# Bidirectional state-space layer with GELU, ternary feed-forward and layer norm

A Trainium2 kernel in raw Bass, and a series of changes to it. Each change is traced through the code, then its result is given.

The kernel handles four sequences of 2048 rows in chunks of `T` = 512; `steps` issues four steps for batch 0, a loop over batches 1 to 3, and four closing steps, so the output of one batch overlaps the input side of the next. The PE projects `x`, split into `x_hi` and `x_lo`, into `pu`; DVE rotates by the phase tables, scans with the decay `rho` and rotates back into `st_f` and `st_b`. The PE then multiplies by `ct` into `py`, DVE adds the skip term, ACT applies GELU, the Pool sums into `s`, and the PE transposes `s` and multiplies it by the centred ternary weights `wc` before DVE and ACT normalise and store. During batch 0 the Pool builds `ternary` in `w`, the PE puts its row means in `py[:, 1, :]`, ACT copies them to `means`, and the Pool's `centre_setup` subtracts them into `wc`. Every engine runs its own queue, and counted semaphores alone order one engine against another.

## The inputs

The reference program's inputs, by name, type and shape:

~~~text
L0_attn_x: float32 [4, 2048, 512]
L0_attn_fwd_log_real: float32 [128]
L0_attn_fwd_imag: float32 [128]
L0_attn_fwd_B_real: float32 [128, 512]
L0_attn_fwd_B_imag: float32 [128, 512]
L0_attn_fwd_C_real: float32 [512, 128]
L0_attn_fwd_C_imag: float32 [512, 128]
L0_attn_fwd_D: float32 [512]
L0_attn_fwd_log_Delta: float32 [128]
L0_attn_bwd_log_real: float32 [128]
L0_attn_bwd_imag: float32 [128]
L0_attn_bwd_B_real: float32 [128, 512]
L0_attn_bwd_B_imag: float32 [128, 512]
L0_attn_bwd_C_real: float32 [512, 128]
L0_attn_bwd_C_imag: float32 [512, 128]
L0_attn_bwd_D: float32 [512]
L0_attn_bwd_log_Delta: float32 [128]
L0_ffn_weight: float32 [512, 512]
~~~

## The kernel

This version passes the check below.

~~~python
import concourse.bass as bass
from concourse import mybir
from contextlib import ExitStack
import numpy as np
P = 128
NB, L, H = 4, 2048, 512
T = 512
NK = L // T
HB = H // P
TB = T // P
EPS = 1e-5
LAM_MIN = 1e-6
MAGIC = 12582912.0
TWO_PI = 2 * np.pi
PI_1 = float(np.float32(6.28125))
PI_2 = float(np.float32(TWO_PI - PI_1))
PI_3 = float(np.float32(TWO_PI - PI_1 - PI_2))
PI_DOWN = float(np.nextafter(np.float32(np.pi), np.float32(0)))
F_, B_ = 0, 1
def build(nc, x_d, bt_d, ct_d, wt_d, d_d, par_d, out_d):
    f32, f32r = mybir.dt.float32, mybir.dt.float32r
    ALU = mybir.AluOpType
    ACT = mybir.ActivationFunctionType
    AX = mybir.AxisListType.X
    ctx = ExitStack()
    with ctx:
        def sb(name, shape, dt=f32):
            return ctx.enter_context(nc.sbuf_tensor(name, [P] + shape, dt))
        def sem(name):
            return ctx.enter_context(nc.semaphore(name))
        x_a = sb("x_a", [HB, T])
        x_hi = sb("x_hi", [2, HB, T], f32r)
        x_lo = sb("x_lo", [2, HB, T], f32r)
        x_b = sb("x_b", [HB, T])
        bt_hi = sb("bt_hi", [HB, 4, P], f32r)
        bt_lo = sb("bt_lo", [HB, 4, P], f32r)
        ct = sb("ct", [4, H])
        wc = sb("wc", [HB, H], f32r)
        d_sb = sb("d_sb", [2, HB])
        tab_in = sb("tab_in", [2, 2, T])
        tab_out = sb("tab_out", [2, 2, T])
        v_f = sb("v_f", [NK, 2, T])
        st_b = sb("st_b", [NK, 2, T])
        v_b = sb("v_b", [2, T])
        z = sb("z", [2, T])
        st_f = sb("st_f", [2, T])
        prod = sb("prod", [2, 2, T])
        y = sb("y", [2 * HB, T])
        s = sb("s", [HB, T])
        s_hi = sb("s_hi", [HB, T], f32r)
        s_lo = sb("s_lo", [HB, T], f32r)
        s_t = sb("s_t", [2, H])
        w = sb("w", [TB, H])
        sums = sb("sums", [2, TB])
        stats = sb("stats", [TB, 6])
        mean_sum = sb("mean_sum", [TB])
        mean_gap = sb("mean_gap", [TB])
        sq_sum = sb("sq_sum", [TB])
        gap_sq = sb("gap_sq", [TB])
        mean_sq = sb("mean_sq", [TB])
        var_e = sb("var_e", [TB])
        neg_mean = sb("neg_mean", [TB])
        rstd = sb("rstd", [TB])
        shift = sb("shift", [TB])
        ident = sb("ident", [P])
        ones = sb("ones", [P])
        small = sb("small", [64])
        minus_half = sb("minus_half", [TB])
        rho = sb("rho", [2])
        scale = sb("scale", [1])
        pu = ctx.enter_context(nc.psum_tensor("pu", [P, 2, 2, T], f32))
        py = ctx.enter_context(nc.psum_tensor("py", [P, 4, T], f32))
        bt_loaded, ct_loaded, wt_loaded, par_loaded = map(sem, (
            "bt_loaded", "ct_loaded", "wt_loaded", "par_loaded"))
        consts_ready, ident_ready = sem("consts_ready"), sem("ident_ready")
        bt_hi_ready, bt_lo_ready = sem("bt_hi_ready"), sem("bt_lo_ready")
        ct_ready = sem("ct_ready")
        exps_ready, decay_ready, theta_ready = sem("exps_ready"), sem("decay_ready"), sem("theta_ready")
        first_sincos, modulus_ready, inverse_ready = map(sem, ("first_sincos", "modulus_ready", "inverse_ready"))
        gain_ready, table_products = sem("gain_ready"), sem("table_products")
        exponent_ready = sem("exponent_ready")
        phase_ready, sincos_ready = sem("phase_ready"), sem("sincos_ready")
        abs_sums, mean_abs, thresholds = sem("abs_sums"), sem("mean_abs"), sem("thresholds")
        ternary_ready, row_means, wc_ready = sem("ternary_ready"), sem("row_means"), sem("wc_ready")
        means_copied = sem("means_copied")
        setup_step, pool_step = sem("setup_step"), sem("pool_step")
        xa_loaded = sem("xa_loaded")
        x_hi_ready, x_lo_ready = sem("x_hi_ready"), sem("x_lo_ready")
        u_done = sem("u_done")
        in_products = sem("in_products")
        zb_ready, outb_products = sem("zb_ready"), sem("outb_products")
        rotated = sem("rotated")
        xb_loaded = sem("xb_loaded")
        zf_ready, outf_products = sem("zf_ready"), sem("outf_products")
        y_done, y_read = sem("y_done"), sem("y_read")
        gelu_ready, s_added = sem("gelu_ready"), sem("s_added")
        s_hi_ready, s_lo_ready = sem("s_hi_ready"), sem("s_lo_ready")
        t_done, t_copied, t_squared = sem("t_done"), sem("t_copied"), sem("t_squared")
        ff_done, w_ready = sem("ff_done"), sem("w_ready")
        stats_ready = sem("stats_ready")
        halves_read, gap_squared, sq_ready = sem("halves_read"), sem("gap_squared"), sem("sq_ready")
        var_ready, rstd_ready, shift_ready = sem("var_ready"), sem("rstd_ready"), sem("shift_ready")
        eps_var = sem("eps_var")
        final_ready, stored = sem("final_ready"), sem("stored")
        def first(b):
            return isinstance(b, int) and b == 0
        def last(b):
            return isinstance(b, int) and b == NB
        def chunk_a(b, k):
            return NK * b + k
        def chunk_b(b, k):
            return NK * (b - 1) + k
        def ahead(b, k):
            return last(b) and 0 < k < NK
        def outputs(b, k):
            here = range(HB if ahead(b, k) else 0, 2 * HB)
            return here, range(HB if ahead(b, k + 1) else 0)
        def following(b, k):
            return (b, k + 1) if k < NK - 1 else (b + 1, 0)
        def slot(b, pos):
            return pos + (b % 2) * (NK - 1 - 2 * pos)
        def rotations(b, k):
            if first(b):
                return 3 * k - 1 if k else 0
            begun = 3 * NK + 1 + 4 * NK * (b - 1)
            if last(b):
                return begun + k
            return begun + (4 * k - 1 if k else 0)
        def out_f_done(b, k):
            return rotations(b, k) + (3 if k == NK - 1 else 1 if last(b) or k == 0 else 2)
        def start(eng, *sems):
            for x in sems:
                eng.sem_inc(x, 16 if x is stored else 1)
        def steps(eng, step):
            for k in range(NK):
                step(0, k)
            with eng.Fori(1, NB) as b:
                for k in range(NK):
                    step(b, k)
            for k in range(NK):
                step(NB, k)
        bt_raw = s[:, :, :].rearrange("p h (c q) -> p h c q", c=4)
        wt_raw = y[:, 0:HB, :]
        ternary = w[:, :, :]
        phase = y[:, HB:2 * HB, :].rearrange("p (d c) t -> p d c t", d=2)
        means = y[:, HB, :]
        th_hi = sb("th_hi", [2], f32r)
        lam_re, is_small, keep, lam_im = small[:, 22:24], small[:, 24:26], small[:, 26:28], small[:, 28:30]
        modulus, temp = small[:, 30:32], small[:, 32:34]
        lr, li, gain = small[:, 34:36], small[:, 36:38], small[:, 48:52]
        block = ctx.enter_context(nc.Block())
        @block.sync
        def _(sp):
            sp.dma_start(small[:, 0:6], par_d).then_inc(par_loaded, 16)
            sp.dma_start(bt_raw, bt_d).then_inc(bt_loaded, 16)
            def load_a(b, k):
                if not (first(b) and k == 0):
                    sp.wait_ge(x_lo_ready, HB * chunk_a(b, k))
                sp.dma_start(x_a[:, :, :], x_d[bass.ds((NK * b) % (NK * NB) + (NK - 1 - k), 1)]
                             .rearrange("o p h t -> p (o h) t")).then_inc(xa_loaded, 16)
            load_a(0, 0)
            def step(b, k):
                if first(b) and k == 0:
                    sp.dma_start(wt_raw, wt_d).then_inc(wt_loaded, 16)
                    sp.dma_start(ct[:, :, :], ct_d).then_inc(ct_loaded, 16)
                    sp.dma_start(d_sb[:, :, :], d_d).then_inc(ct_loaded, 16)
                if not last(b):
                    load_a(*following(b, k))
                if first(b) and k == NK - 1:
                    sp.dma_start(x_b[:, :, :], x_d[0]).then_inc(xb_loaded, 16)
                if not first(b) and not (last(b) and k == NK - 1):
                    if last(b):
                        sp.wait_ge(y_read, 2 * HB * (chunk_b(b, k) + 1))
                    sp.wait_ge(s_added, 1 + 2 * HB * chunk_b(b, k) + (HB if last(b) else 2 * HB))
                    sp.dma_start(x_b[:, :, :], x_d[bass.ds(chunk_b(b, k) + 1, 1)]
                                 .rearrange("o p h t -> p (o h) t")).then_inc(xb_loaded, 16)
            steps(sp, step)
            sp.wait_ge(stored, 16 + 16 * (NB * NK + 1))
        @block.tensor
        def _(pe):
            start(pe, y_done, ff_done)
            def u_products(b, k, directions=(F_, B_)):
                for d in directions:
                    if not (first(b) and k == 0):
                        pe.wait_ge(rotated, rotations(b, k) - (k == 0 or d == F_))
                    if first(b) and k == 0 and d == F_:
                        pe.wait_ge(bt_hi_ready, 1)
                    for c in range(2):
                        for h in range(HB):
                            if d == 0 and c == 0:
                                pe.wait_ge(x_hi_ready, HB * chunk_a(b, k) + h + 1)
                            nc.tensor.matmul(pu[:, d, c, :], bt_hi[:, h, 2 * d + c, :], x_hi[:, k % 2, h, :],
                                             start=(h == 0), stop=False)
                    if first(b) and k == 0:
                        pe.wait_ge(bt_lo_ready, d + 1)
                    for c in range(2):
                        for h in range(HB):
                            nc.tensor.matmul(pu[:, d, c, :], bt_lo[:, h, 2 * d + c, :], x_hi[:, k % 2, h, :],
                                             start=False, stop=False)
                    for c in range(2):
                        for h in range(HB):
                            if d == 0 and c == 0:
                                pe.wait_ge(x_lo_ready, HB * chunk_a(b, k) + h + 1)
                            mm = nc.tensor.matmul(pu[:, d, c, :], bt_hi[:, h, 2 * d + c, :], x_lo[:, k % 2, h, :],
                                                  start=False, stop=(h == HB - 1))
                    mm.then_inc(u_done, 1)
            def y_products(b, k, directions=(F_, B_)):
                n = chunk_b(b, k)
                for d in directions:
                    if d == F_:
                        pe.wait_ge(rotated, rotations(b, k) - (0 if last(b) and k else 2))
                    elif k == 0:
                        pe.wait_ge(rotated, rotations(b, 0))
                    if d == B_ and ahead(b, k) and k > 1:
                        pe.wait_ge(y_read, 2 * HB * (n - 1) + HB)
                    for h in range(HB):
                        if d == B_ and ahead(b, k):
                            acc = pu[:, h // 2, h % 2, :]
                        else:
                            acc = py[:, h, :]
                            if d == F_ and h < 2:
                                pe.wait_ge(w_ready, 1 + TB * n - 1 + h)
                            elif d == F_:
                                pe.wait_ge(t_squared, 1 + TB * n - 3 + h)
                            else:
                                pe.wait_ge(y_read, 2 * HB * n + h + 1)
                        for c in range(2):
                            states = (st_f[:, c, :] if d == F_ else
                                      st_b[:, bass.ds(slot(b - 1, k), 1), c, :].rearrange("p o t -> p (o t)"))
                            mm = nc.tensor.matmul(acc, ct[:, 2 * d + c, P * h:P * h + P], states,
                                                  start=(c == 0), stop=(c == 1))
                        mm.then_inc(y_done, 1)
            def feed_forward(b, k):
                n = chunk_b(b, k)
                pe.wait_ge(y_read, 2 * HB * (n + 1))
                pe.wait_ge(s_added, 1 + 2 * HB * (n + 1))
                def transpose(t):
                    if t >= 2:
                        pe.wait_ge(t_squared, 1 + TB * n + t - 1)
                    for h in range(HB):
                        mm = nc.tensor.transpose(py[:, 2 + t % 2, P * h:P * h + P], s[:, h, P * t:P * t + P],
                                                 ident[:, :])
                    mm.then_inc(t_done, 1)
                def high(t):
                    if t >= 2:
                        pe.wait_ge(w_ready, 1 + TB * n + t - 1)
                    for h in range(HB):
                        nc.tensor.matmul(py[:, t % 2, :], s_hi[:, h, P * t:P * t + P], wc[:, h, :],
                                         start=(h == 0), stop=False)
                def low(t):
                    for h in range(HB):
                        if t == 0:
                            pe.wait_ge(s_lo_ready, HB * n + h + 1)
                        mm = nc.tensor.matmul(py[:, t % 2, :], s_lo[:, h, P * t:P * t + P], wc[:, h, :],
                                              start=False, stop=(h == HB - 1))
                    mm.then_inc(ff_done, 1)
                transpose(0)
                pe.wait_ge(s_hi_ready, HB * (n + 1))
                high(0)
                transpose(1)
                high(1)
                low(0)
                low(1)
                for t in range(2, TB):
                    transpose(t)
                    high(t)
                    low(t)
            def mean_setup():
                pe.wait_ge(abs_sums, 1)
                pe.wait_ge(consts_ready, 1)
                nc.tensor.matmul(py[:, 0, 0:1], ones[:, :], small[:, 40:41], start=True, stop=True)\
                  .then_inc(mean_abs, 1)
            def row_means_setup():
                pe.wait_ge(ternary_ready, 1)
                for h in range(HB):
                    mm = nc.tensor.matmul(py[:, 1, :], ones[:, :], ternary[:, h, :],
                                          start=(h == 0), stop=(h == HB - 1))
                mm.then_inc(row_means, 1)
            def step(b, k):
                if first(b):
                    u_products(b, k)
                elif last(b):
                    y_products(b, k, [F_] if ahead(b, k) else [F_, B_])
                    if ahead(b, k + 1):
                        y_products(b, k + 1, [B_])
                elif k < NK - 1:
                    y_products(b, k)
                    u_products(b, k)
                else:
                    u_products(b, k, [F_])
                    y_products(b, k)
                    u_products(b, k, [B_])
                if not first(b):
                    feed_forward(b, k)
                if first(b) and k == 0:
                    mean_setup()
                if first(b) and k == 2:
                    row_means_setup()
                if first(b) and k == 3:
                    pe.wait_ge(wc_ready, HB)
                    pe.wait_ge(ct_ready, 1)
                    pe.wait_ge(ident_ready, 2)
            steps(pe, step)
        @block.scalar
        def _(act):
            start(act, t_squared, stored)
            act.wait_ge(theta_ready, 1)
            nc.scalar.activation(small[:, 60:62], small[:, 56:58], ACT.Sin)
            nc.scalar.activation(small[:, 58:60], small[:, 62:64], ACT.Sin, scale=-1.0).then_inc(first_sincos, 1)
            act.wait_ge(bt_loaded, 16)
            nc.scalar.activation(bt_hi[:, :, :, :], bt_raw, ACT.Copy).then_inc(bt_hi_ready, 1)
            def tables_setup():
                for d in (F_, B_):
                    act.wait_ge(phase_ready, d + 1)
                    nc.scalar.activation(tab_out[:, d, 1, :], phase[:, d, 0, :], ACT.Sin)
                    nc.scalar.activation(tab_out[:, d, 0, :], phase[:, d, 1, :], ACT.Sin, scale=-1.0)\
                      .then_inc(sincos_ready, 1)
                    if d == F_:
                        act.wait_ge(gain_ready, 1)
                    act.wait_ge(sincos_ready, d + 1)
                    nc.scalar.activation(phase[:, d, 0, :], tab_out[:, d, 1, :], ACT.Identity, scale=gain[:, 2 + d:3 + d])
                    nc.scalar.activation(phase[:, d, 1, :], tab_out[:, d, 1, :], ACT.Identity, scale=gain[:, d:d + 1])\
                      .then_inc(table_products, 1)
            def weights_setup():
                act.wait_ge(wt_loaded, 16)
                nc.scalar.activation(ternary, wt_raw, ACT.Abs, accum_out=small[:, 40:41]).then_inc(abs_sums, 1)
                act.wait_ge(ct_loaded, 32)
                for c in (1, 3):
                    neg = nc.scalar.activation(ct[:, c, :], ct[:, c, :], ACT.Copy, scale=-1.0)
                neg.then_inc(ct_ready, 1)
            def x_high(b, k):
                if not (first(b) and k < 2):
                    act.wait_ge(u_done, 2 * (chunk_a(b, k) - 1))
                act.wait_ge(xa_loaded, 16 * (chunk_a(b, k) + 1))
                for h in range(HB):
                    nc.scalar.activation(x_hi[:, k % 2, h, :], x_a[:, h, :], ACT.Copy).then_inc(x_hi_ready, 1)
            def final(b, k):
                n = chunk_b(b, k)
                act.wait_ge(shift_ready, n + 1)
                halves = 2 if last(b) and k == NK - 1 else 1
                rows = TB // halves
                for i in range(halves):
                    ts = range(rows * i, rows * (i + 1))
                    for t in ts:
                        fin = nc.scalar.activation(w[:, t, :], w[:, t, :], ACT.Identity,
                                                   bias=shift[:, t:t + 1], scale=rstd[:, t:t + 1])
                    fin.then_inc(final_ready, 1)
                    act.wait_ge(final_ready, n + 1 + i)
                    act.dma_start(out_d[bass.ds(n, 1), P * ts[0]:P * (ts[-1] + 1), :]
                                  .rearrange("o (t p) h -> p (o t) h", p=P), w[:, ts[0]:ts[-1] + 1, :])\
                       .then_inc(stored, 16)
            x_high(0, 0)
            def step(b, k):
                if first(b) and k == 0:
                    tables_setup()
                if not first(b):
                    n = chunk_b(b, k)
                    def s_high(h):
                        act.wait_ge(s_added, 1 + 2 * HB * n + HB + h + 1)
                        nc.scalar.activation(s_hi[:, h, :], s[:, h, :], ACT.Copy).then_inc(s_hi_ready, 1)
                    def gelu(n, j):
                        act.wait_ge(y_read, 2 * HB * n + j + 1)
                        nc.scalar.activation(y[:, j, :], y[:, j, :], ACT.Gelu).then_inc(gelu_ready, 1)
                    here, early = outputs(b, k)
                    for j in here:
                        if k and j == (6 if last(b) else 0 if k == NK - 1 else 2):
                            final(b, k - 1)
                        gelu(n, j)
                        if j >= HB + 2:
                            s_high(j - HB - 2)
                    s_high(HB - 2)
                    s_high(HB - 1)
                if not last(b):
                    x_high(*following(b, k))
                if first(b) and k == 0:
                    weights_setup()
                if first(b) and k == NK - 1:
                    act.wait_ge(row_means, 1)
                    nc.scalar.activation(means, py[:, 1, :], ACT.Copy).then_inc(means_copied, 1)
                if not first(b):
                    for t in range(TB):
                        act.wait_ge(t_done, TB * n + t + 1)
                        act.wait_ge(w_ready, 1 + TB * n + max(t - 1, 0))
                        bank = py[:, 2 + t % 2, :]
                        nc.scalar.activation(s_t[:, t % 2, :], bank, ACT.Copy,
                                             accum_out=sums[:, 0, t:t + 1]).then_inc(t_copied, 1)
                        act.wait_ge(t_copied, TB * n + t + 1)
                        nc.scalar.activation(bank, bank, ACT.Square,
                                             accum_out=sums[:, 1, t:t + 1]).then_inc(t_squared, 1)
                    for j in early:
                        gelu(n + 1, j)
                    if k == NK - 1:
                        final(b, k)
            steps(act, step)
        @block.gpsimd
        def _(pool):
            start(pool, s_added)
            count = [0]
            def link(ins):
                count[0] += 1
                ins.then_inc(pool_step, 1)
                pool.wait_ge(pool_step, count[0])
            nc.gpsimd.memset(minus_half[:, :], -0.5)
            link(nc.gpsimd.memset(small[:, 44:48], float(np.e)))
            pool.wait_ge(par_loaded, 16)
            nc.gpsimd.tensor_tensor(small[:, 8:12], small[:, 44:48], small[:, 0:4], ALU.pow).then_inc(exps_ready, 1)
            nc.gpsimd.memset(ones[:, :], 1.0 / H).then_inc(consts_ready, 1)
            nc.gpsimd.memset(ident[:, :], 0.0).then_inc(ident_ready, 1)
            pool.wait_ge(ident_ready, 1)
            nc.gpsimd.affine_select(out=ident[:, :], in_=ident[:, :], compare_op=ALU.not_equal, fill=1.0,
                                    base=0, pattern=[[-1, P]], channel_multiplier=1).then_inc(ident_ready, 1)
            def tt(out, a, b_, op):
                link(nc.gpsimd.tensor_tensor(out, a, b_, op))
            def ts(out, a, s1, s2, op1, op2=None):
                link(nc.gpsimd.tensor_scalar(out, a, s1, s2, op1, op2) if op2 else
                     nc.gpsimd.tensor_scalar(out, a, s1, s2, op1))
            def modulus_setup():
                pool.wait_ge(exps_ready, 1)
                tt(lam_re, small[:, 8:10], small[:, 8:10], ALU.mult)
                tt(is_small, small[:, 4:6], small[:, 4:6], ALU.mult)
                tt(is_small, is_small, lam_re, ALU.add)
                ts(is_small, is_small, LAM_MIN ** 2, None, ALU.is_lt)
                ts(keep, is_small, -1.0, 1.0, ALU.mult, ALU.add)
                ts(is_small, is_small, LAM_MIN, None, ALU.mult)
                tt(lam_re, small[:, 8:10], keep, ALU.mult)
                tt(lam_re, is_small, lam_re, ALU.subtract)
                tt(lam_im, small[:, 4:6], keep, ALU.mult)
                tt(modulus, lam_re, lam_re, ALU.mult)
                tt(temp, lam_im, lam_im, ALU.mult)
                nc.gpsimd.tensor_tensor(modulus, modulus, temp, ALU.add).then_inc(modulus_ready, 1)
            def gain_setup():
                pool.wait_ge(first_sincos, 1)
                pool.wait_ge(decay_ready, 1)
                tt(lr, small[:, 58:60], rho[:, :], ALU.mult)
                tt(li, small[:, 60:62], rho[:, :], ALU.mult)
                ts(lr, lr, -1.0, None, ALU.add)
                tt(gain[:, 0:2], lr, lam_re, ALU.mult)
                tt(temp, li, lam_im, ALU.mult)
                tt(gain[:, 0:2], gain[:, 0:2], temp, ALU.add)
                tt(gain[:, 2:4], li, lam_re, ALU.mult)
                tt(temp, lr, lam_im, ALU.mult)
                tt(gain[:, 2:4], gain[:, 2:4], temp, ALU.subtract)
                pool.wait_ge(inverse_ready, 1)
                nc.gpsimd.tensor_tensor(gain[:, 0:2], gain[:, 0:2], modulus, ALU.mult)
                nc.gpsimd.tensor_tensor(gain[:, 2:4], gain[:, 2:4], modulus, ALU.mult).then_inc(gain_ready, 1)
            modulus_setup()
            pool.wait_ge(exponent_ready, 1)
            nc.gpsimd.tensor_tensor(rho[:, :], small[:, 44:46], small[:, 12:14], ALU.pow).then_inc(decay_ready, 1)
            def weights_low(d):
                pool.wait_ge(bt_hi_ready, 1)
                c = slice(2 * d, 2 * d + 2)
                nc.gpsimd.tensor_tensor(bt_lo[:, :, c, :], bt_raw[:, :, c, :], bt_hi[:, :, c, :].bitcast(f32),
                                        ALU.subtract).then_inc(bt_lo_ready, 1)
            def ternary_setup():
                pool.wait_ge(thresholds, 1)
                link(nc.gpsimd.tensor_scalar(ternary, wt_raw, small[:, 41:42], None, ALU.is_gt))
                link(nc.gpsimd.tensor_scalar(wt_raw, wt_raw, small[:, 42:43], None, ALU.is_lt))
                nc.gpsimd.tensor_tensor(ternary, ternary, wt_raw, ALU.subtract).then_inc(ternary_ready, 1)
            def centre_setup():
                pool.wait_ge(means_copied, 1)
                for h in range(HB):
                    nc.gpsimd.tensor_tensor(wc[:, h, :], ternary[:, h, :], means, ALU.subtract)\
                      .then_inc(wc_ready, 1)
            def x_low(b, k):
                for h in range(HB):
                    pool.wait_ge(x_hi_ready, HB * chunk_a(b, k) + h + 1)
                    nc.gpsimd.tensor_tensor(x_lo[:, k % 2, h, :], x_a[:, h, :], x_hi[:, k % 2, h, :].bitcast(f32),
                                            ALU.subtract)\
                      .then_inc(x_lo_ready, 1)
            def norm_factors(b, k):
                n = chunk_b(b, k)
                pool.wait_ge(var_ready, n + 1)
                nc.gpsimd.tensor_tensor(rstd[:, :], var_e[:, :], minus_half[:, :], ALU.pow).then_inc(rstd_ready, 1)
                pool.wait_ge(rstd_ready, n + 1)
                nc.gpsimd.tensor_tensor(shift[:, :], neg_mean[:, :], rstd[:, :], ALU.mult).then_inc(shift_ready, 1)
            weights_low(F_)
            gain_setup()
            x_low(0, 0)
            weights_low(B_)
            def step(b, k):
                if not first(b):
                    here, early = outputs(b, k)
                    if k and not last(b):
                        norm_factors(b, k - 1)
                    n = chunk_b(b, k)
                    def s_low(h):
                        pool.wait_ge(s_hi_ready, HB * n + h + 1)
                        nc.gpsimd.tensor_tensor(s_lo[:, h, :], s[:, h, :], s_hi[:, h, :].bitcast(f32),
                                                ALU.subtract).then_inc(s_lo_ready, 1)
                    def add(n, j):
                        h = j % HB
                        if j == 0:
                            pool.wait_ge(xb_loaded, 16 * (n + 1))
                            pool.wait_ge(ff_done, 1 + TB * n)
                        pool.wait_ge(gelu_ready, 2 * HB * n + j + 1)
                        if j >= HB:
                            pool.wait_ge(s_added, 1 + 2 * HB * n + h + 1)
                        nc.gpsimd.tensor_tensor(s[:, h, :], (x_b if j < HB else s)[:, h, :], y[:, j, :],
                                                ALU.add).then_inc(s_added, 1)
                    for j in here:
                        add(n, j)
                    for h in range(HB):
                        s_low(h)
                if first(b) and k == NK - 1:
                    centre_setup()
                if not last(b):
                    x_low(*following(b, k))
                if first(b) and k == 1:
                    ternary_setup()
                if not first(b):
                    for j in early:
                        add(n + 1, j)
                    if k == NK - 1 or last(b):
                        norm_factors(b, k)
            steps(pool, step)
        @block.vector
        def _(dve):
            start(dve, w_ready)
            count = [0]
            def link(ins):
                count[0] += 1
                ins.then_inc(setup_step, 1)
                dve.wait_ge(setup_step, count[0])
            V = nc.vector
            def tables_setup():
                jv = z
                link(V.memset(st_f[:, 0, :], 1.0))
                link(V.tensor_tensor_scan(jv[:, 0, :], st_f[:, 0, :], st_f[:, 0, :], 0.0, ALU.mult, ALU.add))
                link(V.tensor_copy(jv[:, 1, ::-1], jv[:, 0, :]))
                dve.wait_ge(exps_ready, 1)
                delta, theta = small[:, 10:12], small[:, 14:16]
                link(V.scalar_tensor_tensor(out=small[:, 12:14], in0=small[:, 8:10], scalar=-1.0, in1=delta,
                                            op0=ALU.mult, op1=ALU.mult))
                V.tensor_tensor(theta, small[:, 4:6], delta, ALU.mult).then_inc(exponent_ready, 1)
                dve.wait_ge(exponent_ready, 1)
                turns, th_lo = small[:, 16:18], small[:, 20:22]
                link(V.tensor_scalar(turns, theta, 1 / TWO_PI, MAGIC, ALU.mult, ALU.add))
                link(V.tensor_scalar(turns, turns, MAGIC, None, ALU.subtract))
                for part in (PI_1, PI_2, PI_3):
                    link(V.scalar_tensor_tensor(out=theta, in0=turns, scalar=-part, in1=theta,
                                                op0=ALU.mult, op1=ALU.add))
                first_sin, first_cos = small[:, 56:58], small[:, 62:64]
                link(V.tensor_scalar(first_sin, theta, PI_DOWN, -PI_DOWN, ALU.min, ALU.max))
                link(V.scalar_tensor_tensor(out=first_cos, in0=first_sin, scalar=-1.0, in1=first_sin,
                                            op0=ALU.mult, op1=ALU.max))
                V.tensor_scalar(first_cos, first_cos, float(np.pi / 2), None, ALU.subtract).then_inc(theta_ready, 1)
                link(V.tensor_copy(th_hi[:, :], theta))
                link(V.tensor_tensor(th_lo, theta, th_hi[:, :].bitcast(f32), ALU.subtract))
                for d in (F_, B_):
                    ph, q = phase[:, d, 0, :], phase[:, d, 1, :]
                    link(V.tensor_scalar(ph, jv[:, d, :], th_hi[:, d:d + 1].bitcast(f32), None, ALU.mult))
                    link(V.tensor_scalar(q, jv[:, d, :], theta[:, d:d + 1], 1 / TWO_PI, ALU.mult, ALU.mult))
                    link(V.tensor_scalar(q, q, MAGIC, MAGIC, ALU.add, ALU.subtract))
                    link(V.scalar_tensor_tensor(out=ph, in0=q, scalar=-PI_1, in1=ph, op0=ALU.mult, op1=ALU.add))
                    link(V.scalar_tensor_tensor(out=ph, in0=q, scalar=-PI_2, in1=ph, op0=ALU.mult, op1=ALU.add))
                    link(V.scalar_tensor_tensor(out=ph, in0=jv[:, d, :], scalar=th_lo[:, d:d + 1], in1=ph,
                                                op0=ALU.mult, op1=ALU.add))
                    link(V.tensor_scalar(ph, ph, PI_DOWN, -PI_DOWN, ALU.min, ALU.max))
                    link(V.scalar_tensor_tensor(out=q, in0=ph, scalar=-1.0, in1=ph, op0=ALU.mult, op1=ALU.max))
                    V.tensor_scalar(q, q, float(np.pi / 2), None, ALU.subtract).then_inc(phase_ready, 1)
                    if d == F_:
                        dve.wait_ge(modulus_ready, 1)
                        V.reciprocal(modulus, modulus).then_inc(inverse_ready, 1)
            def tab_in_setup(d):
                dve.wait_ge(table_products, d + 1)
                if d == F_:
                    dve.wait_ge(gain_ready, 1)
                cos = tab_out[:, d, 0, :]
                V.scalar_tensor_tensor(out=tab_in[:, d, 0, :], in0=cos, scalar=gain[:, d:d + 1],
                                       in1=phase[:, d, 0, :], op0=ALU.mult, op1=ALU.add)
                link(V.scalar_tensor_tensor(out=tab_in[:, d, 1, :], in0=cos, scalar=gain[:, 2 + d:3 + d],
                                            in1=phase[:, d, 1, :], op0=ALU.mult, op1=ALU.subtract))
            def ternary_setup():
                dve.wait_ge(mean_abs, 1)
                link(V.tensor_scalar(scale[:, :], py[:, 0, 0:1], 1.0 / H, EPS, ALU.mult, ALU.max))
                link(V.tensor_scalar(small[:, 41:42], scale[:, :], 0.5, None, ALU.mult))
                V.tensor_scalar(small[:, 42:43], scale[:, :], -0.5, None, ALU.mult).then_inc(thresholds, 1)
            def wide(table):
                return table.to_broadcast([P, 2, T])
            def rotate_in(b, k, d, done):
                n = 2 * chunk_a(b, k) + d
                dve.wait_ge(rotated, done)
                dve.wait_ge(u_done, n + 1)
                V.tensor_tensor(prod[:, 0, :, :], pu[:, d, :, :], wide(tab_in[:, d, 0:1, :]), ALU.mult)
                V.tensor_tensor(pu[:, d, :, :], pu[:, d, :, :], wide(tab_in[:, d, 1:2, :]), ALU.mult)\
                 .then_inc(in_products, 1)
                dve.wait_ge(in_products, n + 1)
                if d == F_:
                    sl = bass.ds(slot(b, NK - 1 - k), 1)
                    re, im = v_f[:, sl, 0, :], v_f[:, sl, 1, :]
                    re, im = (v.rearrange("p o t -> p (o t)") for v in (re, im))
                else:
                    re, im = v_b[:, 0, :], v_b[:, 1, :]
                V.tensor_tensor(re, prod[:, 0, 0, :], pu[:, d, 1, :], ALU.subtract)
                V.tensor_tensor(im, prod[:, 0, 1, :], pu[:, d, 0, :], ALU.add).then_inc(rotated, 1)
            def rotate_out(n, d, re, im, z_ready, products):
                dve.wait_ge(z_ready, n + 1)
                V.tensor_tensor(prod[:, 0, :, :], z[:, :, :], wide(tab_out[:, d, 0:1, :]), ALU.mult)
                V.tensor_tensor(prod[:, 1, :, :], z[:, :, :], wide(tab_out[:, d, 1:2, :]), ALU.mult)\
                 .then_inc(products, 1)
                dve.wait_ge(products, n + 1)
                V.tensor_tensor(re, prod[:, 0, 0, :], prod[:, 1, 1, :], ALU.subtract)
                V.tensor_tensor(im, prod[:, 0, 1, :], prod[:, 1, 0, :], ALU.add).then_inc(rotated, 1)
            def scan_b(b, k, c, done):
                dve.wait_ge(rotated, done)
                if k == 0:
                    init = 0.0
                else:
                    init = st_b[:, bass.ds(slot(b, NK - k), 1), c, 0:1].rearrange("p o t -> p (o t)")
                op = V.tensor_tensor_scan(z[:, c, ::-1], rho[:, B_:B_ + 1].to_broadcast([P, T]), v_b[:, c, ::-1],
                                          init, ALU.mult, ALU.add)
                if c:
                    op.then_inc(zb_ready, 1)
            def out_b(b, k):
                sl = bass.ds(slot(b, NK - 1 - k), 1)
                re, im = (st_b[:, sl, c, :].rearrange("p o t -> p (o t)") for c in range(2))
                if not first(b):
                    dve.wait_ge(y_done, 1 + 2 * HB * (chunk_b(b, k) + 1))
                rotate_out(chunk_a(b, k), B_, re, im, zb_ready, outb_products)
            def scan_f(b, k, c, done):
                dve.wait_ge(rotated, done)
                if k == 0:
                    init = 0.0
                else:
                    init = st_f[:, c, T - 1:T]
                sl = bass.ds(slot(b - 1, k), 1)
                op = V.tensor_tensor_scan(z[:, c, :], rho[:, F_:F_ + 1].to_broadcast([P, T]),
                                          v_f[:, sl, c, :].rearrange("p o t -> p (o t)"), init, ALU.mult, ALU.add)
                if c:
                    op.then_inc(zf_ready, 1)
            def out_f(b, k):
                n = chunk_b(b, k)
                rotate_out(n, F_, st_f[:, 0, :], st_f[:, 1, :], zf_ready, outf_products)
            def read_y(b, k, j):
                n = chunk_b(b, k)
                half, h = divmod(j, HB)
                d = 1 - half if ahead(b, k) else half
                bank = pu[:, h // 2, h % 2, :] if ahead(b, k) and d == B_ else py[:, h, :]
                if j == 0:
                    dve.wait_ge(xb_loaded, 16 * (n + 1))
                if k:
                    dve.wait_ge(s_added, 1 + 2 * HB * n - (2 * HB - 1 - j))
                elif j == 0:
                    dve.wait_ge(s_added, 1 + 2 * HB * n)
                dve.wait_ge(y_done, 1 + 2 * HB * n + j + 1)
                V.scalar_tensor_tensor(out=y[:, j, :], in0=x_b[:, h, :], scalar=d_sb[:, d, h:h + 1],
                                       in1=bank, op0=ALU.mult, op1=ALU.add).then_inc(y_read, 1)
            def norm(b, k, between=()):
                n = chunk_b(b, k)
                between = list(between)
                dve.wait_ge(stored, 16 + 16 * n)
                for t in range(TB):
                    dve.wait_ge(t_copied, TB * n + t + 1)
                    dve.wait_ge(ff_done, 1 + TB * n + t + 1)
                    V.scalar_tensor_tensor(out=w[:, t, :], in0=py[:, t % 2, :], scalar=scale[:, 0:1],
                                           in1=s_t[:, t % 2, :], op0=ALU.mult, op1=ALU.add).then_inc(w_ready, 1)
                    if t == TB - 1:
                        while between:
                            between.pop(0)()
                    dve.wait_ge(w_ready, 1 + TB * n + t + 1)
                    V.bn_stats(stats[:, t, :], w[:, t, :]).then_inc(stats_ready, 1)
                    if between and t < 2:
                        between.pop(0)()
                dve.wait_ge(stats_ready, TB * (n + 1))
                dve.wait_ge(t_squared, 1 + TB * (n + 1))
                V.tensor_tensor(mean_gap[:, :], stats[:, :, 1], stats[:, :, 4], ALU.subtract)
                V.tensor_tensor(mean_sum[:, :], stats[:, :, 1], stats[:, :, 4], ALU.add).then_inc(halves_read, 1)
                V.tensor_tensor(sq_sum[:, :], stats[:, :, 2], stats[:, :, 5], ALU.add)
                V.scalar_tensor_tensor(out=mean_sq[:, :], in0=sums[:, 0, :], scalar=-1 / H, in1=sums[:, 0, :],
                                       op0=ALU.mult, op1=ALU.mult)
                dve.wait_ge(halves_read, n + 1)
                V.scalar_tensor_tensor(out=gap_sq[:, :], in0=mean_gap[:, :], scalar=H / 4, in1=mean_gap[:, :],
                                       op0=ALU.mult, op1=ALU.mult).then_inc(gap_squared, 1)
                V.tensor_scalar(neg_mean[:, :], mean_sum[:, :], -0.5, None, ALU.mult)
                dve.wait_ge(gap_squared, n + 1)
                V.tensor_tensor(gap_sq[:, :], gap_sq[:, :], sq_sum[:, :], ALU.add)
                V.tensor_tensor(mean_sq[:, :], mean_sq[:, :], sums[:, 1, :], ALU.add).then_inc(sq_ready, 1)
                dve.wait_ge(sq_ready, n + 1)
                V.scalar_tensor_tensor(out=var_e[:, :], in0=mean_sq[:, :], scalar=EPS, in1=gap_sq[:, :],
                                       op0=ALU.mult, op1=ALU.add).then_inc(eps_var, 1)
                dve.wait_ge(eps_var, n + 1)
                V.tensor_scalar(var_e[:, :], var_e[:, :], 1 / H, EPS * EPS, ALU.mult, ALU.add).then_inc(var_ready, 1)
            def step(b, k):
                fill = []
                done = rotations(b, k)
                def backward(b, k, done):
                    return [lambda: scan_b(b, k, 0, done), lambda: scan_b(b, k, 1, done), lambda: out_b(b, k)]
                if k and not last(b):
                    fill = backward(b, k - 1, done)
                if not first(b):
                    if not last(b) and k == NK - 1:
                        while fill:
                            fill.pop(0)()
                        fill = [lambda: rotate_in(b, k, F_, out_f_done(b, k) - 2)]
                    here, early = outputs(b, k)
                    for j in here:
                        read_y(b, k, j)
                        if fill:
                            fill.pop(0)()
                while fill:
                    fill.pop(0)()
                def next_forward():
                    nb, nk = (b, k + 1) if k < NK - 1 else (b + 1, 0)
                    before = out_f_done(b, k) - 1
                    scan_f(nb, nk, 0, before)
                    scan_f(nb, nk, 1, before)
                    out_f(nb, nk)
                if not first(b) and k < NK - 1:
                    next_forward()
                if not last(b):
                    if k < NK - 1:
                        done = done + (k > 0) if first(b) else out_f_done(b, k)
                        rotate_in(b, k, F_, done)
                        if first(b) and k == 0:
                            tab_in_setup(B_)
                        rotate_in(b, k, B_, done + 1)
                        if first(b) and k == 0:
                            ternary_setup()
                    else:
                        if first(b):
                            rotate_in(b, k, F_, out_f_done(b, k) - 2)
                        next_forward()
                        rotate_in(b, k, B_, out_f_done(b, k))
                        fill = backward(b, k, out_f_done(b, k) + 1)
                        if first(b):
                            for op in fill:
                                op()
                if not first(b):
                    for j in early:
                        read_y(b, k + 1, j)
                    norm(b, k, fill)
            tables_setup()
            tab_in_setup(F_)
            steps(dve, step)
def kernel(**inputs):
    import numpy as _np
    import concourse.bacc as _bacc
    from concourse import mybir as _mybir
    from concourse.bass_utils import run_bass_kernel_spmd as _run
    a = {n.removeprefix("L0_").removeprefix("attn_"): _np.asarray(v) for n, v in inputs.items()}
    arrays = {
        "x": a["x"].reshape(NB * NK, T, HB, P).transpose(0, 3, 2, 1),
        "bt": _np.stack([a[f"{d}_B_{c}"].T.reshape(HB, P, P) for d in ("fwd", "bwd")
                         for c in ("real", "imag")], 2).transpose(1, 0, 2, 3),
        "ct": _np.stack([a[f"{d}_C_{c}"].T for d in ("fwd", "bwd") for c in ("real", "imag")], 1),
        "wt": a["ffn_weight"].T.reshape(HB, P, H).transpose(1, 0, 2),
        "d": _np.stack([a["fwd_D"].reshape(HB, P).T, a["bwd_D"].reshape(HB, P).T], 1),
        "par": _np.stack([a["fwd_log_real"], a["bwd_log_real"], a["fwd_log_Delta"], a["bwd_log_Delta"],
                          a["fwd_imag"], a["bwd_imag"]], 1),
    }
    arrays = {n: _np.ascontiguousarray(v) for n, v in arrays.items()}
    nc = _bacc.Bacc("TRN2", target_bir_lowering=False, num_devices=1)
    args = [nc.dram_tensor(f"{n}_dram", v.shape, _mybir.dt.from_np(v.dtype), kind="ExternalInput").ap()
            for n, v in arrays.items()]
    out = nc.dram_tensor("out_dram", (NB * NK, T, H), _mybir.dt.float32, kind="ExternalOutput").ap()
    build(nc, *args, out)
    r = _run(nc, [{f"{n}_dram": v for n, v in arrays.items()}], core_ids=[0])
    return r.results[0]["out_dram"].reshape(NB, L, H)
~~~

## The check

Each version is built for the chip and then run in the instruction-level simulator with its race detector on. The run must end, and the outputs must be finite and agree with the reference within bounds. A version can fail by a data race (a PSUM bank conflict among them), a semaphore race, a deadlock, NaN or inf, wrong values, a read of memory that it has not written, or a refusal by the build. The simulator fills memory that was never written with NaN and refuses most reads of bytes that still belong to an earlier tile.

## Change 1, to the kernel above

~~~diff
--- before.py
+++ after.py
@@ -143,7 +143,7 @@
         wt_raw = y[:, 0:HB, :]
         ternary = w[:, :, :]
         phase = y[:, HB:2 * HB, :].rearrange("p (d c) t -> p d c t", d=2)
-        means = y[:, HB, :]
+        means = s_t[:, 0, :]
         th_hi = sb("th_hi", [2], f32r)
         lam_re, is_small, keep, lam_im = small[:, 22:24], small[:, 24:26], small[:, 26:28], small[:, 28:30]
         modulus, temp = small[:, 30:32], small[:, 32:34]
@@ -234,6 +234,8 @@
                 n = chunk_b(b, k)
                 pe.wait_ge(y_read, 2 * HB * (n + 1))
                 pe.wait_ge(s_added, 1 + 2 * HB * (n + 1))
+                if k == 0:
+                    pe.wait_ge(wc_ready, HB)
                 def transpose(t):
                     if t >= 2:
                         pe.wait_ge(t_squared, 1 + TB * n + t - 1)
@@ -294,10 +296,9 @@
                     feed_forward(b, k)
                 if first(b) and k == 0:
                     mean_setup()
-                if first(b) and k == 2:
+                if first(b) and k == 3:
                     row_means_setup()
-                if first(b) and k == 3:
-                    pe.wait_ge(wc_ready, HB)
+                    pe.wait_ge(means_copied, 1)
                     pe.wait_ge(ct_ready, 1)
                     pe.wait_ge(ident_ready, 2)
             steps(pe, step)
@@ -454,6 +455,7 @@
             def ternary_setup():
                 pool.wait_ge(thresholds, 1)
                 link(nc.gpsimd.tensor_scalar(ternary, wt_raw, small[:, 41:42], None, ALU.is_gt))
+            def ternary_end():
                 link(nc.gpsimd.tensor_scalar(wt_raw, wt_raw, small[:, 42:43], None, ALU.is_lt))
                 nc.gpsimd.tensor_tensor(ternary, ternary, wt_raw, ALU.subtract).then_inc(ternary_ready, 1)
             def centre_setup():
@@ -507,6 +509,8 @@
                     x_low(*following(b, k))
                 if first(b) and k == 1:
                     ternary_setup()
+                if first(b) and k == 2:
+                    ternary_end()
                 if not first(b):
                     for j in early:
                         add(n + 1, j)
~~~

This change puts `means` in `s_t[:, 0, :]`, splits the ternary work over two Pool steps, runs `row_means_setup` at `k == 3`, and moves the PE's `wc_ready` wait into `feed_forward`. Two things are to be checked: whether `s_t[:, 0, :]` keeps the means until `centre_setup` has read them, and whether `py[:, 1, :]` is copied out before `y_products` writes that bank.

ACT writes `s_t[:, 0, :]` in step (0, 3), and `centre_setup` reads it in four subtractions, each raising `wc_ready` by one. The next writer of the row is ACT's copy for `t` = 0 in step (1, 0), behind a wait for `t_done` = 1. The PE raises `t_done` in `transpose(0)`, which stands after `pe.wait_ge(wc_ready, HB)` with `HB` = 4. All four reads end before the row is overwritten.

`row_means_setup` fills `py[:, 1, :]` in step (0, 3), and the PE then waits at `pe.wait_ge(means_copied, 1)`, which ACT's copy raises when it completes. `y_products(1, 0)` writes that bank at `h` = 1, after this wait, so the copy comes first.

The waits run forward: `ternary_end` raises `ternary_ready` in the Pool's step (0, 2), then come `row_means` from the PE, `means_copied` from ACT and `wc_ready` from the Pool. `wt_raw` lies in `y`, which `read_y` first writes after `y_done` = 2, past the PE's `means_copied` wait. `ternary` lies in `w`; `norm` writes `w` only after `ff_done` = 2, and the PE raises that past its `wc_ready` wait.

Verdict: it passes the check.

Result: the version passed the check.

## Change 2, to the kernel above

~~~diff
--- before.py
+++ after.py
@@ -457,9 +457,9 @@
                 link(nc.gpsimd.tensor_scalar(wt_raw, wt_raw, small[:, 42:43], None, ALU.is_lt))
                 nc.gpsimd.tensor_tensor(ternary, ternary, wt_raw, ALU.subtract).then_inc(ternary_ready, 1)
             def centre_setup():
-                pool.wait_ge(means_copied, 1)
+                pool.wait_ge(row_means, 1)
                 for h in range(HB):
-                    nc.gpsimd.tensor_tensor(wc[:, h, :], ternary[:, h, :], means, ALU.subtract)\
+                    nc.gpsimd.tensor_tensor(wc[:, h, :], ternary[:, h, :], py[:, 1, :], ALU.subtract)\
                       .then_inc(wc_ready, 1)
             def x_low(b, k):
                 for h in range(HB):
~~~

This change makes `centre_setup` wait on `row_means` instead of `means_copied` and subtract `py[:, 1, :]` directly instead of the copy in `means`. Two things are to be checked: whether `py[:, 1, :]` holds the row means until all `HB` subtractions have read it, and whether a `nc.gpsimd.tensor_tensor` may take its second input from the buffer in which `py` lies.

`row_means_setup` raises `row_means` with its last matmul into `py[:, 1, :]`, and the Pool waits for that count of 1. The next PE write to the bank is in `y_products(1, 0)`, after `pe.wait_ge(wc_ready, HB)`; `wc_ready` gets one increment from each of the four subtractions. In order of events, the row means outlast the Pool's reads.

`py` is made by `nc.psum_tensor("py", [P, 4, T], f32)`, and the changed line gives `py[:, 1, :]` to `nc.gpsimd.tensor_tensor` as its second input. The Trainium skill, page "PSUM — Partial Sum Buffer", states that GpSimd has no read or write port to PSUM and that an operation there with a PSUM operand fails verification. The subtraction for `h` = 0, emitted at `k == NK - 1`, is refused, and no semaphore bears on that.

The diff holds a second fault. ACT still copies `py[:, 1, :]` into `means`, but `wc_ready` no longer follows `means_copied`, so `y_products(1, 0)` may write the bank during that copy. That race needs a run; the build stops first.

Verdict: the build refuses it.

Result: the version was refused by the build.

~~~text
ValueError: I-2355 (InstTensorTensor): ins[1], tensor 'py', is in PSUM, which the Pool engine (nc.gpsimd) cannot read or write, and the compiler refuses it. Issue this instruction on nc.vector or nc.scalar, or give it a tensor in SBUF
  line 515, in _: steps(pool, step)
  line 136, in steps: step(0, k)
  line 505, in step: centre_setup()
  line 462, in centre_setup: nc.gpsimd.tensor_tensor(wc[:, h, :], ternary[:, h, :], py[:, 1, :], ALU.subtract)\
~~~

## Change 3, to the kernel above

~~~diff
--- before.py
+++ after.py
@@ -454,6 +454,7 @@
             def ternary_setup():
                 pool.wait_ge(thresholds, 1)
                 link(nc.gpsimd.tensor_scalar(ternary, wt_raw, small[:, 41:42], None, ALU.is_gt))
+            def ternary_end():
                 link(nc.gpsimd.tensor_scalar(wt_raw, wt_raw, small[:, 42:43], None, ALU.is_lt))
                 nc.gpsimd.tensor_tensor(ternary, ternary, wt_raw, ALU.subtract).then_inc(ternary_ready, 1)
             def centre_setup():
@@ -507,6 +508,8 @@
                     x_low(*following(b, k))
                 if first(b) and k == 1:
                     ternary_setup()
+                if first(b) and k == 2:
+                    ternary_end()
                 if not first(b):
                     for j in early:
                         add(n + 1, j)
~~~

This change splits the Pool's `ternary_setup`, leaving the first comparison at `k == 1` and running the second comparison and the subtraction as `ternary_end` at `k == 2`. Two things are to be checked: whether `wt_raw`, `ternary` and `small[:, 42:43]` stay untouched between the two parts, and whether `x_low(0, 3)`, ahead of `ternary_end`, can finish while the PE waits on `ternary_ready` in `row_means_setup`.

`wt_raw` is `y[:, 0:HB, :]`, `ternary` is `w`, and `small[:, 42:43]` is written by DVE before `thresholds` rises. Between the two parts the Pool runs `x_low(0, 3)`, which writes `x_lo` only. `link` makes the Pool wait for the first comparison, so the second may overwrite `wt_raw`. DVE's `read_y` writes `y` first after `y_done` = 2, and `norm` writes `w` after `ff_done` = 2; the PE raises both past its wait for `wc_ready` = 4, which itself follows `ternary_ready`. The three operands stay as they were.

`x_low(0, 3)` needs `x_hi_ready` 13 to 16 from ACT's `x_high(0, 3)`. That waits for `u_done` = 4, raised by `u_products(0, 1)`, a full PE step before `row_means_setup`.

It also waits for `xa_loaded` = 64. SP issues `load_a(0, 3)` once `x_lo_ready` is 12, which `x_low(0, 2)` gives in the Pool's step (0, 1), ahead of `ternary_setup`. Neither count depends on `ternary_ready`, so `x_low(0, 3)` ends, `ternary_end` follows, and the PE goes on.

Verdict: it passes the check.

Result: the version passed the check.

## Change 4, on top of change 3

~~~diff
--- before.py
+++ after.py
@@ -294,9 +294,8 @@
                     feed_forward(b, k)
                 if first(b) and k == 0:
                     mean_setup()
-                if first(b) and k == 2:
+                if first(b) and k == 3:
                     row_means_setup()
-                if first(b) and k == 3:
                     pe.wait_ge(wc_ready, HB)
                     pe.wait_ge(ct_ready, 1)
                     pe.wait_ge(ident_ready, 2)
~~~

This change moves the PE's `row_means_setup` from step `k == 2` to step `k == 3`, after `u_products(0, 3)` and directly before the waits on `wc_ready`, `ct_ready` and `ident_ready`. Two things are to be checked: whether PE, ACT and Pool can all pass their waits on `row_means`, `means_copied` and `wc_ready` in that step, and whether `ternary` and `py[:, 1, :]` stay intact until their last setup readers finish.

In step (0, 3) the PE first runs `u_products(0, 3)`. Its waits are `rotated` 7 and 8, from `rotate_in` in DVE's step (0, 2), and `x_hi_ready` and `x_lo_ready` up to 16, from `x_high(0, 3)` and `x_low(0, 3)`. In the version it starts from, the Pool raises `ternary_ready` in `ternary_end` of step (0, 2), before it reaches `centre_setup`. So the PE can raise `row_means`.

ACT's `x_high(1, 0)` precedes its `row_means` wait and needs `u_done` = 6, given by `u_products(0, 2)`. ACT then raises `means_copied`, the Pool raises `wc_ready` to 4, and the PE passes; `ct_ready` and `ident_ready` come from earlier instructions. The chain PE, ACT, Pool, PE runs forward without a circle.

`ternary` is `w`, read by the four matmuls and the four subtractions. DVE's `norm` writes `w` after `ff_done` = 2, which the PE raises past `wc_ready` = 4. `py[:, 1, :]` is rewritten by `y_products(1, 0)`, also past that wait, and `wc_ready` follows `means_copied`. Both buffers last until their readers finish.

Verdict: it passes the check.

Result: the version passed the check.
